# A change to a kernel

A Trainium2 kernel in raw Bass. Each change is traced through the code before it is run; then its result is given, and at the end why.

## The inputs

The reference program's inputs, by name, type and shape:

~~~text
x: float32 [8, 256, 128]
ctx_768: float32 [8, 256, 96]
L0_xattn_W_Q: float32 [128, 128]
L0_xattn_W_K: float32 [96, 128]
L0_xattn_W_V: float32 [96, 128]
L0_xattn_W_O: float32 [128, 128]
L0_xattn_ln_lat_g: float32 [128]
L0_xattn_ln_lat_b: float32 [128]
L0_xattn_ln_in_g: float32 [96]
L0_xattn_ln_in_b: float32 [96]
L0_ffn_W_r: float32 [128, 128]
L0_ffn_W_k: float32 [128, 128]
L0_ffn_W_v: float32 [128, 128]
L0_ffn_mu_r: float32 [128]
L0_ffn_mu_k: float32 [128]
L1_xattn_Wq: float32 [128, 128]
L1_xattn_bq: float32 [128]
L1_xattn_Wk: float32 [96, 128]
L1_xattn_bk: float32 [128]
L1_xattn_Wv: float32 [96, 128]
L1_xattn_bv: float32 [128]
L1_xattn_W1: float32 [128, 256]
L1_xattn_b1: float32 [256]
L1_xattn_W2: float32 [256, 128]
L1_xattn_b2: float32 [128]
L1_ffn_router_w: float32 [8, 128]
L1_ffn_w_gate: float32 [8, 256, 128]
L1_ffn_w_up: float32 [8, 256, 128]
L1_ffn_w_down: float32 [8, 128, 256]
L2_xattn_Wq: float32 [128, 128]
L2_xattn_bq: float32 [128]
L2_xattn_Wk: float32 [96, 128]
L2_xattn_bk: float32 [128]
L2_xattn_Wv: float32 [96, 128]
L2_xattn_bv: float32 [128]
L2_xattn_Wo: float32 [128, 128]
L2_xattn_bo: float32 [128]
L2_ffn_ln_g: float32 [128]
L2_ffn_ln_b: float32 [128]
L2_ffn_rW: float32 [128, 8]
L2_ffn_rb: float32 [8]
L2_ffn_W1: float32 [8, 128, 256]
L2_ffn_b1: float32 [8, 256]
L2_ffn_W2: float32 [8, 256, 128]
L2_ffn_b2: float32 [8, 128]
L3_xattn_ln1_g: float32 [128]
L3_xattn_ln1_b: float32 [128]
L3_xattn_ln2_g: float32 [96]
L3_xattn_ln2_b: float32 [96]
L3_xattn_Wq: float32 [128, 128]
L3_xattn_bq: float32 [128]
L3_xattn_Wk: float32 [96, 128]
L3_xattn_bk: float32 [128]
L3_xattn_Wv: float32 [96, 128]
L3_xattn_bv: float32 [128]
L3_xattn_Wo: float32 [128, 128]
L3_xattn_bo: float32 [128]
L3_ffn_gate_w: float32 [8, 128]
L3_ffn_w1: float32 [8, 128, 128]
L3_ffn_w2: float32 [8, 128, 128]
L3_ffn_w3: float32 [8, 128, 128]
L3_ffn_w1s: float32 [1, 128, 128]
L3_ffn_w2s: float32 [1, 128, 128]
L3_ffn_w3s: float32 [1, 128, 128]
~~~

## The kernel

This version passes the check below. Parts that the changes do not touch are left out, as marked.

~~~python
from contextlib import ExitStack
import math
import concourse.bass as bass
from concourse import mybir
import numpy as np
F32 = mybir.dt.float32
BF16 = mybir.dt.bfloat16
I32 = mybir.dt.int32
ALU = mybir.AluOpType
ACT = mybir.ActivationFunctionType
AX = mybir.AxisListType.X
P = 128
B = 8
T = 256
D = 128
C = 96
NT = B * T // P
EPS = 1e-5
NBLK = 4
BLK = B * T // NBLK
BT = BLK // P
E = 8
HEADS = {"att0": 8, "att1": 16, "att2": 8}
SLOTS = {
    "att0": [(0, 0), (0, 1), (1, 0), (1, 1), (0, 2), (2, 0)],
    "att1": [(0, 0), (0, 1), (1, 0), (1, 1), (0, 2), (2, 0)],
    "att2": [(0, 0), (0, 1), (1, 0), (1, 1), (0, 2), (2, 0)],
}
TWO_ONES = float(np.array([0x3F803F80], np.uint32).view(np.float32)[0])
MAXROW = {"att0": 96, "att1": 48, "att2": 96}
HALF = P // 2
HALVES = {"att0": 1, "att1": 2, "att2": 1}
PACKS = {
    "consts": [("ident", 128), ("index", 8), ("upper", 128), ("iota", 128), ("earlier", 64), ("fulls", 8)],
    "att0": [("wq", 128), ("wk", 128), ("wv", 128), ("xg", 1), ("xb", 1), ("cg", 1), ("cb", 1), ("wo", 128)],
    "ffn0": [("wr", 128), ("wk", 128), ("wv", 128), ("mur", 1), ("muk", 1)],
    "att1": [("wq", 128), ("wk", 128), ("wv", 128), ("bq", 1), ("bk", 1), ("bv", 1),
             ("w1", 256), ("b1", 2), ("w2", 256), ("bo", 128)],
    "moe1": [("router", 8), ("experts", 6144)],
    "att2": [("wq", 128), ("wk", 128), ("wv", 128), ("bq", 1), ("bk", 1), ("bv", 1), ("wo", 128), ("bo", 128)],
    "moe2": [("router", 8), ("rb", 8), ("xg", 1), ("xb", 1), ("experts", 4096), ("b1", 16), ("b2", 1024)],
    "att3": [("wq", 128), ("wk", 128), ("wv", 128), ("bq", 1), ("bk", 1), ("bv", 128), ("wo", 128), ("bo", 128),
             ("xg", 1), ("xb", 1), ("cg", 1), ("cb", 1)],
    "moe3": [("router", 8), ("w1", 9 * 128), ("w3", 9 * 128), ("w2", 9 * 128)],
}
STAGES = [s for s in PACKS if s != "consts"]
ATT = ("att0", "att1", "att2")
FLOWS = {"att0": ("att0", "att1"), "att2": ("att2",)}
EARLY = ("att2", 0)
EARLY_BEATS = [(), (), (), (0, 1), (2, 3), (4, 5), (6,), (7,)]
MOE = ("moe1", "moe2", "moe3")
SORTED = ("moe1", "moe2")
EXPERT = {"moe1": 768, "moe2": 512}
PARTS = 2
FIRST_PART = 4
PART = (range(0, 2 * FIRST_PART), range(2 * FIRST_PART, NT))
NORMED = {"moe1": (range(0, 6), range(6, 8), range(8, 14), range(14, NT)), "moe2": (range(0, 6), range(6, 8), range(8, 14), range(14, NT))}
CHUNKS = {"moe1": ((0, 1, 2, 3), (4, 5), (6, 7), (8, 9, 10, 11), (12, 13), (14, 15)),
          "moe2": ((0, 1, 2, 3), (4, 5), (6, 7), (8, 9, 10, 11), (12, 13), (14, 15))}
TURN_BANKS = {"moe1": (4, 4, 4, 0, 1, 5), "moe2": (4, 4, 4, 0, 1, 5), "att3": (6, 0, 0, 0), "moe3": (0, 1, 6, 7)}
def part_tiles(g):
    return E + (2 * P * len(PART[g]) - E) // P
PART_AT = (0, part_tiles(0))
TILES = (part_tiles(0), part_tiles(1))
ALL_TILES = sum(TILES)
AHEAD = 6
STORED_AFTER = 9
KEPT = 4
BACK = 16
# ... lines 70 to 78 stand in the diff
             "logits": ((0, 2),), "top": (0, 3), "pick": ((0, 4), (0, 4), (0, 4)), "mark": (0, 5), "exp": (0, 6), "rank": (0, 6),
# ... lines 80 to 87 stand in the diff
EARLY_TILES = (33, 35, 36, 37, 39, 41, 43, 45)
JOIN_TILES = {"moe1": (30, 32, 33, 35, 37, 39, 41, 43), "moe2": (30, 32, 34, 36, 39, 41, 43, 45)}
PLUS_TILES = range(5, 5 + NT)
JOIN_STEPS = {1: (8,), 2: (9, 10, 11), 3: (12,), 4: (13, 14, 15)}
LAST_TILES = {"stats": 37, "norm": 40, "turn": 41}
FETCHED_EARLY = 4
IN_FLIGHT = 3
TAKEN_OUT = -1e30
PIECES = {"moe1": 12, "moe2": 6}
SLOTS_TILE = 41
LOAD_STEPS = {"ctxt": -14, "moe1": -13, "att2": -1, "att3": 0}
REGISTERS = 3
SEND_TILE = 4
FETCH_TILE = 25
ROW_BEATS = {8: [1, 2, 3, 4, 4, 5, 5, 6], 16: [1 + u for u in range(16)]}
MAX_CHAIN = {8: (0, 2, 2), 16: (0, 3, 3)}
RING = 8
GROUP = 4
STRIP = P // GROUP
REGIONS = 2
COL_BEAT = {8: 3, 16: 8}
GROUP_LAG = {8: 5, 16: 6}
GROUP_BEATS = {8: 1, 16: 2}
VALUE_BEAT = {8: 4, 16: 12}
NORM_BEAT = {8: 4, 16: 7}
PLACE_BEAT = {8: 5, 16: 13}
ROOT_BEAT = {8: 0, 16: 4}
BIAS_BEAT = {8: 3, 16: 11}
HOMES = 4
MIX_BEATS = {"stats": (5, 5), "rstd": (6, 6), "norm": (7, 10), "turn": (3, 7), "turned": (4, 8), "rk": (6, 10), "gate": (7, 11),
             "gated": (5, 9), "mixed": (6, 10)}
CHAIN = ("turn", "finish", "turn_o", "ot", "proj", "proj_b", "hid", "proj2", "proj2_b", "residual")
CHAIN_BEATS = {8: (1, 2, 4, 5, 6, None, None, None, None, 7), 16: (1, 2, 5, 5, 8, 9, 10, 12, 13, 14)}
H = HEADS
PER_BATCH = {s: (1, 8) for s in ATT}
PER_MIX = {"ffn0": (1, 8)}
ALL_ATT = {s: (1, 8) for s in (*ATT, "att3")}
AT_ONCE = ("moe1", "moe2", "att3", "moe3")
GROUPS = {"moe1": PART, "moe2": PART, "att3": tuple(range(t, t + BT) for t in range(0, NT, BT)),
          "moe3": (range(0, 2 * BT), range(2 * BT, NT))}
ROUTE_STEPS = {"moe1": 33, "moe2": 33, "moe3": 17}
NORM_GROUPS = {s: (len(NORMED[s] if s in SORTED else GROUPS[s]), 1) for s in AT_ONCE}
CHUNKED = {s: (len(CHUNKS[s]), 1) for s in SORTED}
PER_TILE = {s: (ALL_TILES, 1) for s in SORTED}
EVENTS = {
    "stats_taken": {**PER_BATCH, **NORM_GROUPS},
    "moments_ready": {**PER_BATCH, **NORM_GROUPS},
    "var_ready": {**PER_BATCH, **NORM_GROUPS},
    "rstd_ready": {**PER_BATCH, **NORM_GROUPS},
    "z_ready": {**PER_BATCH, **{s: (4, 1) for s in AT_ONCE}, **CHUNKED},
    "zt_psum": {**PER_BATCH, **{s: (4, 1) for s in AT_ONCE}, **CHUNKED, "att3": (8, 1)},
    "zt_ready": {**PER_BATCH, **{s: (4, 1) for s in AT_ONCE}, **CHUNKED, "att3": (8, 1)},
    "x_plus": {"moe2": (2 + NT, 1)},
    "x_updated": {**ALL_ATT, "moe3": (1, 4)},
    "joined": {s: (NT, 1) for s in SORTED},
    "qk_psum": ALL_ATT,
    "v_psum": ALL_ATT,
    "qk_ready": ALL_ATT,
    "v_ready": ALL_ATT,
    "o_ready": ALL_ATT,
    "ot_psum": ALL_ATT,
    "ot_ready": ALL_ATT,
    "proj_psum": ALL_ATT,
    "xb_ready": {s: (1, 8) for s in ("att1", "att2", "att3")},
    "qk0_ready": PER_BATCH, "qkrest_ready": PER_BATCH, "qk1_ready": PER_BATCH, "qk2_ready": PER_BATCH,
    "rows_psum": {s: (H[s], 8) for s in ATT},
    "max_done": {s: (H[s], 8) for s in ATT},
    "max_split": {s: (3, 8) for s in ATT},
    "max_ready": PER_BATCH,
    "maxt_psum": PER_BATCH,
    "maxt_ready": PER_BATCH,
    "cols_psum": {s: (H[s], 8) for s in ATT},
    "exp_ready": {s: (H[s], 8) for s in ATT},
    "av_done": {s: (H[s] // GROUP, 8) for s in ATT},
    "nd_ready": {s: (REGIONS, 8) for s in ATT},
    "nd_psum": PER_BATCH,
    "den_read": PER_BATCH,
    "hid_psum": {"att1": (1, 8)},
    "hid_ready": {"att1": (1, 8)},
    "mix_stats_taken": PER_MIX,
# ... lines 168 to 197 left out
    "gate_done": {"moe1": (ALL_TILES, 1), "moe3": (9, 4)},
# ... lines 199 to 232 left out
def build(nc, args, out):
    counts = Counts()
    done = counts.done
    with ExitStack() as ctx:
# ... lines 237 to 323 left out
        place = sb("place", [P, 2, len(PART[0])])
# ... lines 325 to 329 left out
        up_kept = {"moe1": exps[:, 0:2, :], "moe2": ht[:, 1, 0, :].rearrange("p (n c) -> p n c", n=2)}
        turned = ht[:, 1, 1, :].rearrange("p (n c) -> p n c", n=2)
# ... lines 332 to 362 left out
        def max_chain(link):
            return lambda s: [row_beats(s)[-1] + MAX_CHAIN[H[s]]["split turn copy".split().index(link)]]
# ... lines 365 to 422 left out
        def logits_at(s, tiles):
            if s in SORTED:
                first = GROUPS[s][0 if tiles[0] in GROUPS[s][0] else 1][0]
                bank, at = (SIDE, 0) if first else (TURN, 2 * T - len(GROUPS[s][0]) * E if s == "moe1" else 0)
# ... lines 427 to 518 left out
        def _(sp):
# ... lines 520 to 533 left out
            def load_at(g):
                if g == LOAD_STEPS["ctxt"]:
                    sp.dma_start(ctxt_sb[:, :], args["ctxt"]).then_inc(loaded["ctxt"], 16)
                for s in ("moe1", "att2", "att3"):
# ... lines 538 to 569 left out
            def pass_tiles(s):
                for j in range(ALL_TILES + STORED_AFTER):
# ... lines 572 to 575 left out
                    if s == "moe1" and j - STORED_AFTER == SLOTS_TILE:
# ... lines 577 to 584 left out
            def spread_first(s, p):
                if s == "att1" and p < HOMES:
                    sp.wait_ge(rows_filled, max(p + 1, 3))
                if (s, p) == EARLY:
                    wait(sp, "experts_ready", "moe1", 0)
# ... lines 590 to 610 left out
            for flow in FLOWS:
                if flow == "att2":
                    pass_tiles("moe1")
                for g, heads, (s, p), (sm, m), (sa, a), (sd, d), (sn, n) in steps_of(flow):
# ... lines 615 to 625 left out
                    if flow == "att2" and 1 <= p <= PIECES["moe2"]:
                        wait(sp, "y_psum", "moe1", 0)
                        load_piece("moe2", p - 1)
            pass_tiles("moe2")
# ... lines 630 to 657 left out
        def _(dve):
# ... lines 659 to 758 left out
            def beat(flow, step, u):
# ... lines 760 to 794 left out
                if nxt in SORTED:
# ... lines 796 to 810 left out
                    for part in range(2):
                        if (tail, u) == SORT_STEPS[nxt]["place"][part]:
                            place_tokens(nxt, 0, part)
                    if sort_at(nxt, "weigh", tail, u):
                        place_tokens(nxt, 0, 2)
                        take_shares(nxt, 0)
                if flow == EARLY[0] and 2 <= u < 6 and valid(total + tail + 2) and total + tail + 2 >= FETCHED_EARLY:
                    if u % 2 == 0:
                        join_outputs("moe1", 2 * (total + tail + 2) + (u - 2) // 2)
# ... lines 820 to 1009 left out
            def place_tokens(s, g, part):
# ... lines 1011 to 1029 left out
                if part == 1:
# ... lines 1031 to 1033 left out
                    chain(dve.tensor_reduce(place[:, :, 0:n], each, AX, ALU.add))
                    dve.tensor_copy(placed[:, :, ts], place[:, :, 0:n]).then_inc(sem["placed_ready"], 1)
# ... lines 1036 to 1060 left out
            def beside_tile(s, j):
# ... lines 1062 to 1068 left out
                if j == at["place"]:
                    place_tokens(s, 1, 0)
                    place_tokens(s, 1, 1)
                if j == at["load"]:
# ... lines 1073 to 1103 left out
            def sorted_tiles(s):
                down_bias = load_down_bias(s, 0) if s == "moe2" else None
                for j in range(-2, ALL_TILES + 2):
                    if 0 <= j + 2 < ALL_TILES:
                        dve.wait_ge(sem["taken_psum"], done("taken_psum", s, 0, j + 2))
                        dve.wait_ge(sem["up_psum"], done("up_psum", s, 0, j)) if j >= 0 else None
                        if s == "moe1":
# ... lines 1111 to 1114 left out
                    if s == "moe1" and 0 <= j < ALL_TILES:
                        dve.wait_ge(sem["gate_done"], done("gate_done", s, 0, j))
                        dve.wait_ge(sem["y_psum"], done("y_psum", s, 0, j - 2)) if j >= 2 else None
                        dve.tensor_tensor(turned[:, j % 2, :], ps[:, j % 2, T:2 * T], gate_of[:, j % 2, :], ALU.mult)\
# ... lines 1119 to 1121 left out
                    if 0 <= j - 2:
# ... lines 1123 to 1126 left out
                        if s == "moe1":
# ... lines 1128 to 1188 left out
        def _(pool):
# ... lines 1190 to 1247 left out
            def attention(flow):
# ... lines 1249 to 1255 left out
                for tail, heads, (s, p), (sm, m), (sa, a), (sd, d), (sn, n) in steps_of(flow):
# ... lines 1257 to 1259 left out
                    for u in range(heads):
# ... lines 1261 to 1286 left out
                        i, odd = divmod(H[s] * tail + u - SEND_FROM[nxt], SEND_EVERY[nxt]) if nxt in SORTED else (0, 1)
# ... lines 1288 to 1290 left out
                        if flow == EARLY[0] and u in (3, 7) and valid(b) and b >= FETCHED_EARLY:
                            for k in range(2):
                                fetch_output("moe1", 2 * b + u // 4, k)
# ... lines 1294 to 1304 left out
            def send_row(s, g, t, k):
# ... lines 1306 to 1314 left out
                else:
                    flow = "att" + s[3:]
                    done_heads = SEND_FROM[s] + SEND_EVERY[s] * n - COL_BEAT[H[flow]]
# ... lines 1318 to 1336 left out
            def sorted_tiles(s):
# ... lines 1338 to 1341 left out
                for t in range(2 * FETCHED_EARLY):
                    for k in range(2):
                        fetch_output(s, t, k)
                    if s == "moe1" and t == 4:
# ... lines 1346 to 1377 left out
        def _(act):
# ... lines 1379 to 1430 left out
            def beat(flow, step, u):
# ... lines 1432 to 1434 left out
                if nxt in SORTED:
                    if (tail, u) in SORT_STEPS[nxt]["turned"]:
                        copy_all(nxt, [SORT_STEPS[nxt]["turned"].index((tail, u))])
                    if sort_at(nxt, "exp", tail, u):
                        route_exp(nxt, 0)
                if u == mix_at("turned", heads) and f1 is not None:
# ... lines 1441 to 1444 left out
                if u == mix_at("turned", heads) and f2 is not None:
# ... lines 1446 to 1616 left out
            def sorted_tiles(s):
                nc.scalar.activation(nbias[:, 0:1], neghalf[:, 0, 0:1], ACT.Silu if s == "moe1" else ACT.Gelu)
                copy_all(s, [len(CHUNKS[s]) - 1])
                if s == "moe1":
# ... lines 1621 to 1658 left out
            def gelu_tiles(s):
                up_bias = load_up_bias(s, 0)
                up_at = load_up_place(s, 0)
                for j in range(-2, ALL_TILES):
                    if 0 <= j + 2 < ALL_TILES:
                        up_at = copy_up_weights(s, j + 2, up_at)
                    if 0 <= j:
                        act.wait_ge(sem["up_psum"], done("up_psum", s, 0, j))
                        act.wait_ge(sem["y_psum"], done("y_psum", s, 0, j - 2)) if j >= 2 else None
                        for c in range(2):
                            last = nc.scalar.activation(turned[:, j % 2, c * P:(c + 1) * P], ps[:, j % 2, c * P:(c + 1) * P], ACT.Gelu,
# ... lines 1670 to 1672 left out
                    if j == LAST_TILES["turn"] + 1:
# ... lines 1674 to 1698 left out
        def _(pe):
            pe.wait_ge(const_ready, 5)
            def turn(s, p):
# ... lines 1702 to 1811 left out
            def turn_max(s, m):
                wait(pe, "max_ready", s, m)
                wait(pe, "placed_ready", "moe1", 0, 0) if (s, m) == ("att1", B - 1) else None
# ... lines 1815 to 1834 left out
            def beat(flow, step, u):
# ... lines 1836 to 1854 left out
                for st, b, _ in due(flow, step, u, "d", chain("turn")):
# ... lines 1856 to 1858 left out
                if u == mix_at("turn", heads) and (f1 is not None or f2 is not None):
                    wait(pe, "qk_ready", s, p)
                    wait(pe, "hid_ready", sd, d - 1) if sd == "att1" and valid(d - 1) else None
                if u == mix_at("turn", heads) and f2 is not None:
# ... lines 1863 to 1867 left out
                if u == mix_at("turn", heads) and f1 is not None:
# ... lines 1869 to 1913 left out
                for st, b, _ in due(flow, step, u, "m", max_chain("turn")):
# ... lines 1915 to 1921 left out
                if valid(n) and u == NORM_BEAT[heads] + 2 and (s, p) != EARLY:
# ... lines 1923 to 1926 left out
                    turn(sn, n)
                if nxt in SORTED:
                    if (tail, u) in SORT_STEPS[nxt]["turn"]:
                        if tail <= 0:
                            wait(pe, "qk_ready", FLOWS[flow][-1], 99)
                            wait(pe, "hid_ready", "att1", B - 5) if nxt == "moe1" else None
                        else:
                            wait(pe, "max_done", FLOWS[flow][-1], 99)
                        turn_all(nxt, [SORT_STEPS[nxt]["turn"].index((tail, u))])
# ... lines 1936 to 1938 left out
                    if sort_at(nxt, "rank", tail, u):
                        wait(pe, "maxt_ready", "att1", B - 2) if nxt == "moe1" else None
                        rank_tokens(nxt, 0)
                    if sort_at(nxt, "logits2", tail, u):
                        logits(nxt, 1, NORMED[nxt][-2])
                    if sort_at(nxt, "load", tail, u):
# ... lines 1945 to 1949 left out
            def attention(flow):
# ... lines 1951 to 1953 left out
                turn(first, 0) if (first, 0) != EARLY else None
# ... lines 1955 to 2040 left out
            def beside_last_tiles(e):
                first = EARLY[0]
                if e == 2:
                    pe.wait_ge(loaded[first], 16)
                    turn(first, 0)
                for u in EARLY_BEATS[e]:
                    beat(first, next(steps_of(first)), u)
                if e == E - 1:
                    wait(pe, "qk_ready", first, 0)
                    turn(first, 1)
# ... lines 2051 to 2068 left out
            def sorted_tiles(s):
                turn_all(s, [len(CHUNKS[s]) - 1])
                for j in range(-2, ALL_TILES + 2):
# ... lines 2072 to 2087 left out
                    if 0 <= j - 1 < ALL_TILES:
# ... lines 2089 to 2091 left out
                        for c in range(2):
                            last = pe.matmul(ps[:, 3 + (j - 1) % 2, 0:D], turned[:, (j - 1) % 2, c * P:(c + 1) * P],
# ... lines 2094 to 2098 left out
                    if j == SORT_BEATS[s]["rank"]:
                        rank_tokens(s, 1)
                    if s == "moe1" and j in EARLY_TILES:
                        beside_last_tiles(EARLY_TILES.index(j))
                    if s == "moe2" and j == LAST_TILES["turn"]:
# ... lines 2104 to 2152 left out
def columns(inputs):
# ... lines 2154 to 2192 left out
    got["moe1"] = {"router": f[n + "router_w"].T, "experts": np.concatenate([*wide, down], axis=2).reshape(P, -1)}
# ... lines 2194 to 2231 left out
~~~

## The check

Each version is built for the chip and then run in the instruction-level simulator with its race detector on. The run must end, and the outputs must be finite and agree with the reference within bounds. A version can fail by a data race, a semaphore race, a deadlock, NaN or inf, wrong values, a read of memory that it has not written, or a refusal by the build. The simulator fills memory that was never written with NaN and refuses most reads of bytes that still belong to an earlier tile. The race detector takes semaphore waits and drains, with what follows from them, as order. Queue order serves between TensorE's matmuls and transposes, except in the row-tile case below; on another engine it does not order a compute instruction's write after an earlier compute instruction's read, whatever the distance. It also counts as data races, when nothing orders them, two engines on one PSUM bank and 32-partition quadrant, reads included; two matmuls from different row tiles of one tiling mode into one bank and quadrant; and two Pool instructions in which different Q7 cores both read or both write the same 16 partitions, the cores being counted from each operand's start partition. A wait on an engine's compute instruction covers its earlier compute instructions. Most reads of SBUF or PSUM bytes last written under another tensor's name are refused, padding included.

## Change 1, to the kernel above

~~~diff
--- before.py
+++ after.py
@@ -70,9 +70,9 @@
 SORT_STEPS = {
     "moe1": {"stats": ((-2, 14), (-1, 11), (2, 11)), "rstd": ((-2, 15), (-1, 12), (2, 12)),
              "norm": ((-1, 2), (-1, 4), (-1, 14), (2, 15), (3, 0)),
-             "turn": ((-1, 8), (-1, 10), (0, 0), (3, 2), (3, 3)), "turned": ((-1, 9), (-1, 11), (0, 1), (3, 3), (3, 4)),
+             "turn": ((-1, 8), (-1, 10), (0, 0), (3, 6), (3, 6)), "turned": ((-1, 9), (-1, 11), (0, 1), (3, 7), (3, 7)),
              "logits": ((-1, 12), (-1, 13), (0, 2)), "top": (0, 3), "pick": ((0, 4), (0, 5), (0, 6)), "mark": (0, 7), "exp": (0, 8),
-             "rank": (0, 9), "place": ((0, 10), (0, 11)), "weigh": (1, 12), "load": (2, 6), "logits2": (3, 6)},
+             "rank": (0, 9), "place": ((1, 0), (1, 0)), "weigh": (1, 12), "load": (2, 6), "logits2": (3, 9)},
     "moe2": {"stats": ((-2, 5), (-1, 5), (2, 5)), "rstd": ((-2, 7), (-1, 7), (2, 5)),
              "norm": ((-1, 0), (-1, 0), (0, 0), (3, 5), (3, 5)),
              "turn": ((-1, 2), (-1, 4), (0, 1), (3, 5), (3, 6)), "turned": ((-1, 3), (-1, 5), (0, 2), (3, 6), (3, 7)),
@@ -80,8 +80,8 @@
              "place": ((0, 7), (0, 7)), "weigh": (1, 3), "load": (2, 3), "logits2": (3, 7)}}
 FIRST_LOGITS = {"moe1": (range(0, 3), range(3, 6), range(6, 8)), "moe2": (range(0, 8),)}
 EARLY_STATS = {"moe1": {(-2, 9): 0, (-2, 12): 1, (0, 13): 4, (1, 13): 5}, "moe2": {}}
-SEND_FROM = {"moe1": 13, "moe2": 7}
-SEND_EVERY = {"moe1": 2, "moe2": 1}
+SEND_FROM = {"moe1": 20, "moe2": 7}
+SEND_EVERY = {"moe1": 1, "moe2": 1}
 ZERO_STEPS = range(-14, -2)
 ZEROINGS = len(ZERO_STEPS) + 1
 SORT_BEATS = {s: {"logits": -2, "top": -2, "pick": -2, "mark": -2, "rank": -1, "place": 0, "load": 3} for s in SORTED}
~~~

### Trace

1. The diff, hunk by hunk.
 - `SORT_STEPS["moe1"]["turn"]`: entries 3 and 4 go from (3, 2), (3, 3) to (3, 6), (3, 6). PE, chunks 3 and 4 (tiles 8-11 and 12-13), `TURN_BANKS` 0 and 1, event `zt_psum`.
 - `"turned"`: entries 3 and 4 go from (3, 3), (3, 4) to (3, 7), (3, 7). Scalar engine, event `zt_ready`.
 - `"place"`: (0, 10), (0, 11) become (1, 0), (1, 0). Vector engine, buffers `place`, `placed`, semaphore `placed_ready`.
 - `"logits2"`: (3, 6) becomes (3, 9). PE, tiles `NORMED["moe1"][-2]` = range(8, 14).
 - `SEND_FROM["moe1"]` 13 to 20, `SEND_EVERY["moe1"]` 2 to 1. Pool sends of part 0.

2. Place. Both entries are now equal. Does one of the two parts get lost? The Vector engine's beat reads `for part in range(2):` and `if (tail, u) == SORT_STEPS[nxt]["place"][part]: place_tokens(nxt, 0, part)`. At (1, 0), part 0 matches and is issued, then part 1 matches and is issued, ending in the `placed_ready` increment. Both run once and in order. The loop over `part` closes this.

3. Place against its neighbours. Rank is at (0, 9), before (1, 0); weigh is at (1, 12), after it. PE waits for `placed_ready` in `turn_max` only for `("att1", B - 1)`. The beat at which that maximum is turned depends on `row_beats(s)[-1]` and the step offsets; `ROW_BEATS[16]` ends at 16 and the turn lag is 3, so 19, which is beat 3 of the following step. With att1's "m" position in the pipeline left out, its exact tail cannot be fixed. This point stays open.

4. Sends. Old: `divmod(16 * tail + u - 13, 2)`. New: `divmod(16 * tail + u - 20, 1)`, so `odd` is always 0 and `i` = 0 falls at tail 1, u 4; i = 7 at (1, 11); i = 15 at (2, 3). The first send follows place at (1, 0) by four beats. The formula `done_heads = SEND_FROM[s] + SEND_EVERY[s] * n - COL_BEAT[H[flow]]` gives 20 + n - 8 = 12 for n = 0, following the new constants. The use of `done_heads` and the wait for the placing are left out; nothing printed shows a fault.

5. Turn on PE. The lines are `if (tail, u) in SORT_STEPS[nxt]["turn"]:` and `turn_all(nxt, [SORT_STEPS[nxt]["turn"].index((tail, u))])`. Does the equal pair here issue two chunks?
 - First trip, (-1, 8): `index` gives 0, chunk 0.
 - (-1, 10): 1. (0, 0): 2.
 - (3, 6): membership is true once, and `index` returns the first match, 3. Chunk 3 is turned.
 - No other beat equals entry 4, so index 4 is never returned.
 - Later, `sorted_tiles` issues `turn_all(s, [len(CHUNKS[s]) - 1])`, which is chunk 5.
 Chunks turned: 0, 1, 2, 3, 5. Chunk 4, tiles 12 and 13, is never turned in the printed lines. In the old table (3, 3) was distinct and gave index 4.

6. Turned on the Scalar engine. `if (tail, u) in SORT_STEPS[nxt]["turned"]:` with `copy_all(nxt, [... .index((tail, u))])` behaves the same: at (3, 7) only chunk 3 is copied; `sorted_tiles` does chunk 5 through `copy_all(s, [len(CHUNKS[s]) - 1])`. Chunk 4 is never copied. Neither engine has a loop like place's to cover the duplicate.

7. Consequence in counts. `EVENTS` gives `zt_psum` and `zt_ready` `**CHUNKED`, with `CHUNKED["moe1"]` = (6, 1): six increments, in chunk order. Let the base before moe1 be K. After (3, 6) `zt_psum` is K + 4, where K + 5 was expected after chunk 4; `zt_ready` likewise stops at K + 4 after (3, 7).
 - PE next meets `logits2` at (3, 9), covering tiles 8-13, which include chunk 4. The body of `logits` is left out, but a wait for chunk 4's copy would be for K + 5. The only later increment for moe1 is chunk 5's, which needs PE to proceed past this beat: a cycle.
 - If that wait were absent, PE's chunk 5 turn raises `zt_psum` only to K + 5, while the Scalar engine's copy of chunk 5 expects K + 6. Later PE work needs `zt_ready`, so this stalls too.

8. Could never-written memory be met first instead? A read of the missing tiles' transposed data by `logits` would follow its wait; the wait cannot be met, so no such read takes place. The exact wait line is unseen, which leaves some doubt. The normalising entries, (2, 15) and (3, 0), are unaltered and lie before (3, 6).

9. Weighing. The place and send moves show no proven fault, though step 3 is open. The duplicated turn and turned entries lose chunk 4 on every schedule, because `.index` returns 3 for both. Six increments are counted and five are issued; the wait for the missing one never passes. The forecast is a hang, first at the `logits2` beat of PE or, failing that, at chunk 5's copy.

Verdict before the run: it deadlocks (chance of passing: 3 in 100).

### Result

The version deadlocked.

~~~text
DeadlockException: Deadlock detected!
simulate(): machine quiescent with 41 timeline(s) still parked — deadlock:
  core 0 I-11961: parked on SemWait { wait: SyncWait { sync_type: semaphore, id: 106, ant_name: Some("zt_ready"), wait_mode: sem_ge_imm, wait_value: Some(21), wait_reg: None }, receive_overhead_ns: 29 }
  core 0 I-1933: parked on SemWait { wait: SyncWait { sync_type: semaphore, id: 176, ant_name: Some("taken_psum"), wait_mode: sem_ge_imm, wait_value: Some(1), wait_reg: None }, receive_overhead_ns: 7 }
[cut]
~~~

## Trying a fix

Steps 5 to 7 found this fault. The wait on `zt_ready` for 21 is their K + 5, with K = 16 from the eight increments each of att0 and att1. Both equal pairs need every matching chunk issued, on PE and on the Scalar engine.

~~~diff
--- before.py
+++ after.py
@@ -1435,5 +1435,7 @@
                 if nxt in SORTED:
                     if (tail, u) in SORT_STEPS[nxt]["turned"]:
-                        copy_all(nxt, [SORT_STEPS[nxt]["turned"].index((tail, u))])
+                        for nth, due_at in enumerate(SORT_STEPS[nxt]["turned"]):
+                            if due_at == (tail, u):
+                                copy_all(nxt, [nth])
                     if sort_at(nxt, "exp", tail, u):
                         route_exp(nxt, 0)
@@ -1933,5 +1935,7 @@
                         else:
                             wait(pe, "max_done", FLOWS[flow][-1], 99)
-                        turn_all(nxt, [SORT_STEPS[nxt]["turn"].index((tail, u))])
+                        for nth, due_at in enumerate(SORT_STEPS[nxt]["turn"]):
+                            if due_at == (tail, u):
+                                turn_all(nxt, [nth])
                     if (tail, u) in SORT_STEPS[nxt]["logits"]:
                         wait(pe, "v_ready", FLOWS[flow][-1], 99) if nxt == "moe2" else wait(pe, "zt_ready", nxt, 0, 1)
~~~

At (3, 6) PE now turns chunks 3 and 4 into banks 0 and 1, and at (3, 7) the Scalar engine copies both, so `zt_ready` reaches 21 before `logits2` at (3, 9) needs it. Distinct beats still issue one chunk each, and all beats of the change stay. The remaining risk is a second fault in the moved placing or sends, or a clash over banks 0 and 1 at the later beats, since their other users are left out. Chance of passing: 82 in 100.

The patched version passed the check.

The run confirms that issuing both chunks of an equal pair ends the deadlock, and that the moved placing, sends and use of banks 0 and 1 pass this check; the patched version was not run on a chip. The patch cures the fault and gives up no part of the change. Distinct beats in the table are another place to mend it. That `logits2` needs the 21 rests on a left-out body. No run tested either hunk alone.

## Why change 1 failed

The rule is in the code: `.index((tail, u))` returns the first matching entry, and the beat calls it once, so an equal pair yields one chunk and not two. The old table kept these lines safe, because each of its `turn` and `turned` entries had a beat of its own.

A chip would hang too (not run): the instructions for chunk 4's increments are not in the program, and the Trainium skill's page on debugging hangs names unsatisfiable semaphore waits as a cause.

The trace in hindsight. The cause was reached: steps 5 and 6 decided it, and step 7 gave the count.

Step 7 inferred the `logits` wait from a body left out; the message confirms that a wait for that count exists, though not which engine holds it. Its alternative, a stall at chunk 5's copy, was not needed. Step 3 left the place timing open and step 4 rested on left-out lines. The patched version keeps the moved place, sends and `logits2`, which settles both for the simulator.

To carry over. When a schedule table's entries are made equal, check how each consumer looks them up: a membership test with `.index` issues only the first of an equal pair, while a loop comparing each entry issues both. Then count the semaphore increments against the declared events.
